# A change to a kernel

A Trainium2 kernel in Tile for eight cores. Each change is traced through the code before it is run; then its result is given, and at the end why.

## The inputs

From the reference program:

~~~python
kernel_name = 'mk_vit_tower_d1_tok_img1024_r4_202159'
~~~

The reference program's inputs, by name, type and shape, before any split over the cores:

~~~text
x: bfloat16 [64, 3, 96, 96]
L0_tok_ln1_g: bfloat16 [768]
L0_tok_ln1_b: bfloat16 [768]
L0_tok_W_proj: bfloat16 [768, 256]
L0_tok_b_proj: bfloat16 [256]
L0_tok_ln2_g: bfloat16 [256]
L0_tok_ln2_b: bfloat16 [256]
L0_tok_cls_token: bfloat16 [1, 1, 256]
L0_tok_pos_emb: bfloat16 [1, 37, 256]
L0_attn_Wq: bfloat16 [256, 256]
L0_attn_bq: bfloat16 [256]
L0_attn_Wk: bfloat16 [256, 256]
L0_attn_bk: bfloat16 [256]
L0_attn_Wv: bfloat16 [256, 256]
L0_attn_bv: bfloat16 [256]
L0_ffn_router_w: bfloat16 [256, 8]
L0_ffn_router_b: bfloat16 [8]
L0_ffn_w1: bfloat16 [8, 256, 1024]
L0_ffn_b1: bfloat16 [8, 1024]
L0_ffn_w2: bfloat16 [8, 1024, 256]
L0_ffn_b2: bfloat16 [8, 256]
L0_ffn_ln_g: bfloat16 [256]
L0_ffn_ln_b: bfloat16 [256]
~~~

## The kernel

This version passes the check below.

~~~python
from concourse import mybir
import concourse.bass as bass
from concourse.libnrt import PhysicalAddress
from concourse.replica_groups import get_dma_mask_from_physical, logical_to_physical_core_id
BF = mybir.dt.bfloat16
F16 = mybir.dt.float16
F32 = mybir.dt.float32
U32 = mybir.dt.uint32
AF = mybir.ActivationFunctionType
ALU = mybir.AluOpType
AX = mybir.AxisListType
ALLC = ("core_a", "core_b", "hbm")
G = [list(range(8))]
NT = 296
TW = [111, 111, 74]
TO = [0, 111, 222]
CAP = 444
EPS = 1e-5
def input_shard_spec():
    return {
        "x": (ALLC, None, None, None),
        "L0_ffn_w1": (ALLC, None, None),
        "L0_ffn_b1": (ALLC, None),
        "L0_ffn_w2": (ALLC, None, None),
        "L0_ffn_b2": (ALLC, None),
    }
def kernel(tc, ins, outs):
    nc = tc.nc
    V, S, P, T = nc.vector, nc.scalar, nc.gpsimd, nc.tensor
    out = outs[0]
    ins = {k: v[(slice(None),) * len(v.shape)] for k, v in ins.items()}
    ydr = nc.dram_tensor("ydr", [8 * NT, 256], BF)
    osrc = nc.dram_tensor("osrc", [8 * NT, 256], BF)
    with tc.sbuf_pool(name="cst", bufs=1) as cp, tc.sbuf_pool(name="wk", bufs=1) as wk, \
            tc.sbuf_pool(name="sm", bufs=1) as sm:
        xs = [cp.tile([96, 768], BF, name=f"xs{c}") for c in range(3)]
        W = cp.tile([128, 2, 3, 256], BF, name="W")
        gb = cp.tile([128, 2, 2, 3], BF, name="gb")
        rows = cp.tile([1, 4, 256], BF, name="rows")
        Wq = cp.tile([128, 2, 256], BF, name="Wq")
        Wk = cp.tile([128, 2, 256], BF, name="Wk")
        Wv = cp.tile([128, 2, 256], BF, name="Wv")
        bq = cp.tile([128, 2], BF, name="bq")
        bc = cp.tile([128, 6, 256], BF, name="bc")
        pos = cp.tile([111, 256], BF, name="pos")
        rw = cp.tile([128, 2, 8], BF, name="rw")
        rbb = cp.tile([128, 8], BF, name="rbb")
        w1 = cp.tile([128, 2, 1024], BF, name="w1")
        w2 = cp.tile([128, 8, 256], BF, name="w2")
        b1n = cp.tile([8, 128], BF, name="b1n")
        b2b = cp.tile([128, 256], BF, name="b2b")
        onesb = cp.tile([128, 512], BF, name="onesb")
        idb = cp.tile([128, 128], BF, name="idb")
        idh = cp.tile([128, 128], F16, name="idh")
        idf = cp.tile([128, 128], F32, name="idf")
        zc = cp.tile([128, 1], F32, name="zc")
        osm = cp.tile([128, 111], BF, name="osm")
        PT = wk.tile([128, 6, NT], BF, name="PT")
        SQ = wk.tile([128, 6, NT], BF, name="SQ")
        xw = [wk.tile([96, 6, 128], BF, name=f"xw{c}") for c in range(3)]
        epst = cp.tile([128, 1], F32, name="epst")
        mb = cp.tile([128, 1], F32, name="mb")
        zm = cp.tile([111, 111], BF, name="zm")
        amask = cp.tile([111, 111], BF, name="amask")
        g6 = cp.tile([128, 6], F32, name="g6")
        whi = [wk.tile([128, 257], BF, name=f"whi{c}") for c in range(6)]
        wlo = [wk.tile([128, 256], BF, name=f"wlo{c}") for c in range(6)]
        csB = cp.tile([128, 256], F32, name="csB")
        cc = cp.tile([128, 256], F32, name="cc")
        pb = cp.tile([111, 256], F32, name="pb")
        vals = cp.tile([2, 256], BF, name="vals")
        msk = cp.tile([2, 111], BF, name="msk")
        M = cp.tile([128, 2, 256], F16, name="M")
        ucol = cp.tile([128, 2], F32, name="ucol")
        WvT = cp.tile([128, 2, 256], BF, name="WvT")
        rws = cp.tile([128, 8], F32, name="rws")
        rwc = cp.tile([128, 2, 8], F32, name="rwc")
        b1T = cp.tile([128, 8], F32, name="b1T")
        psA = tc.psum_pool(name="psA", bufs=2)
        pa = psA.__enter__()
        def bank(shape, dt=F32, tag="b"):
            return pa.tile(shape, dt, tag=tag, bufs=1 if tag in ("c0", "wd") else 2, name="bk")
        def warm(pool_tile, n, w=512):
            for _ in range(n):
                T.matmul(pool_tile, onesb[:, 0:128], onesb[:, 0:w], start=True, stop=True)
        xin = ins["x"]
        sy = nc.sync
        KO = (0, 3, 1, 4, 2, 5)
        Wf = W[:].rearrange("p h c e -> p (h c) e")
        gcol = gb[:].rearrange("p a h c -> p a (h c)")
        def xload(eng, c):
            eng.dma_start(out=xs[c][:], in_=xin[:, c, :, :].rearrange("b (q i) w -> b q (i w)", i=8))
        def col(name, j):
            return ins[name].rearrange("(h p c) -> p h c", h=2, c=3)
        ms_ = tc.manual_schedule(engines={mybir.EngineType.PE, mybir.EngineType.Activation, mybir.EngineType.DVE,
                                          mybir.EngineType.Pool, mybir.EngineType.SP})
        ms_.__enter__()
        if True:
            xload(sy, 0)
            S.dma_start(out=W[:], in_=ins["L0_tok_W_proj"].rearrange("(h p c) e -> p h c e", h=2, c=3))
            sy.dma_start(out=gb[:, 0, :, :], in_=col("L0_tok_ln1_g", 0))
            xload(S, 1)
            xload(sy, 2)
            S.preload_act_table_set("natural_log_exp_and_others")
            sy.dma_start(out=gb[:, 1, :, :], in_=col("L0_tok_ln1_b", 1))
            sy.dma_start(out=vals[0:1, :], in_=ins["L0_tok_ln2_b"].unsqueeze(0))
            for b in range(3):
                sy.dma_start(out=pos[b * 37:(b + 1) * 37, :], in_=ins["L0_tok_pos_emb"][0, :, :])
            sy.dma_start(out=bc[:, 0, :], in_=ins["L0_tok_ln2_g"].partition_broadcast(128))
            sy.dma_start(out=Wq[:], in_=ins["L0_attn_Wq"].rearrange("(j p) h -> p j h", j=2))
            sy.dma_start(out=Wk[:], in_=ins["L0_attn_Wk"].rearrange("(j p) h -> p j h", j=2))
            sy.dma_start(out=Wv[:], in_=ins["L0_attn_Wv"].rearrange("(j p) h -> p j h", j=2))
            sy.dma_start(out=w1[:], in_=ins["L0_ffn_w1"][0, :, :].rearrange("(j p) h -> p j h", j=2))
            sy.dma_start(out=w2[:], in_=ins["L0_ffn_w2"][0, :, :].rearrange("(j p) o -> p j o", j=8))
            sy.dma_start(out=b1n[:], in_=ins["L0_ffn_b1"][0, :].rearrange("(j p) -> j p", j=8))
            sy.dma_start(out=bc[:, 2, :], in_=ins["L0_ffn_ln_g"].partition_broadcast(128))
            sy.dma_start(out=bc[:, 3, :], in_=ins["L0_ffn_ln_b"].partition_broadcast(128))
            V.memset(onesb[:], 1.0)
            V.memset(osm[:], 1.0 / 128.0)
            V.memset(zc[:], 0.0)
            V.memset(epst[:], EPS)
            V.memset(PT[:].rearrange("p k (b n) -> p k b n", b=8)[:, :, :, 0:1], 0.0)
            for c in range(6):
                V.memset(whi[c][:, 256:257], 1.0)
            P.affine_select(idb[:], onesb[:, 0:128], [[-1, 128]], ALU.is_equal, 0.0, base=0, channel_multiplier=1)
            P.dma_start(out=rows[:, 0, :], in_=ins["L0_tok_b_proj"].unsqueeze(0))
            P.dma_start(out=vals[1:2, :], in_=ins["L0_tok_cls_token"][0, 0, :].unsqueeze(0))
            P.dma_start(out=bq[:], in_=ins["L0_attn_bq"].rearrange("(j p) -> p j", j=2))
            P.dma_start(out=rw[:], in_=ins["L0_ffn_router_w"].rearrange("(j p) e -> p j e", j=2))
            for b in range(3):
                P.affine_select(mb[:], zc[:] if b == 0 else mb[:], [[0, 1]], ALU.not_equal, -1e4, base=-37 * b, channel_multiplier=1)
            wb = bank([128, 512], tag="wd")
            warm(wb[:], 5)
            pps = []
            def reorder(c):
                V.tensor_copy(xw[c][:].rearrange("p w (i j) -> p w i j", i=8),
                              xs[c][:].rearrange("p (i w j) -> p w i j", i=8, w=6))
            def transp(c):
                pp = bank([128, 6, 96], BF, tag=("c0", "c1", "c1")[c])
                for w in range(6):
                    T.transpose(pp[:, w, :], xw[c][:, w, :], idb[0:96, 0:96])
                pps.append(pp)
            def patch(c, s):
                src = pps[c][:].rearrange("p w (b h s) -> p s b h w", b=8, s=2)[:, s]
                dst = PT[:, s * 3 + c, :].rearrange("p (b n) -> p b n", b=8)[:, :, 1:37].rearrange("p b (h w) -> p b h w", h=6)
                S.copy(dst, src)
            def mkhi(q):
                V.tensor_scalar(whi[q][:, 0:256], Wf[:, q, :], g6[:, q:q + 1], None, ALU.mult)
            def mklo(q):
                V.scalar_tensor_tensor(wlo[q][:], Wf[:, q, :], g6[:, q:q + 1], whi[q][:, 0:256], ALU.mult, ALU.subtract)
            def square(q):
                S.activation(SQ[:, q, :], PT[:, q, :], AF.Square)
            reorder(0)
            V.tensor_copy(idh[:], idb[:])
            V.tensor_copy(idf[:], idb[:])
            transp(0)
            warm(wb[:, 0:256], 5, 256)
            patch(0, 0)
            patch(0, 1)
            V.tensor_copy(g6[:], gb[:, 0, :, :].rearrange("p h c -> p (h c)"))
            mkhi(0)
            mkhi(3)
            reorder(1)
            transp(1)
            warm(wb[:, 0:256], 3, 256)
            square(0)
            patch(1, 0)
            patch(1, 1)
            reorder(2)
            transp(2)
            warm(wb[:, 0:256], 2, 256)
            mkhi(1)
            mkhi(4)
            square(3)
            mkhi(2)
            mkhi(5)
            patch(2, 0)
            patch(2, 1)
            for q in KO:
                mklo(q)
            for q in (1, 4, 2, 5):
                square(q)
            aps = []
            csp = bank([128, 2, 256])
            def proj(t):
                n, o = TW[t], TO[t]
                ap_ = bank([111, 260], tag=f"c{t}")
                for i, q in enumerate(KO):
                    T.matmul(ap_[0:n, 0:257], PT[:, q, o:o + n], whi[q][:], start=(i == 0), stop=False)
                if t == 0:
                    for k in range(6):
                        T.matmul(csp[:, 0, :], gcol[:, 0, k:k + 1].to_broadcast([128, 128]), Wf[:, k, :], start=(k == 0), stop=(k == 5))
                for i, q in enumerate(KO):
                    T.matmul(ap_[0:n, 0:256], PT[:, q, o:o + n], wlo[q][:], start=False, stop=(i == 5))
                for i, q in enumerate(KO):
                    T.matmul(ap_[0:n, 258:259], SQ[:, q, o:o + n], onesb[:, 0:1], start=(i == 0), stop=(i == 5))
                aps.append(ap_)
            proj(0)
            S.mul(csB[:], csp[:, 0, :], -1.0 / 768.0)
            P.dma_start(out=rbb[:], in_=ins["L0_ffn_router_b"].partition_broadcast(128))
            P.dma_start(out=bc[:, 5, :], in_=ins["L0_attn_bv"].partition_broadcast(128))
            P.dma_start(out=b2b[:], in_=ins["L0_ffn_b2"][0, :].partition_broadcast(128))
            V.memset(msk[:], 1.0)
            mk3 = msk[:].rearrange("r (b n) -> r b n", b=3)
            P.affine_select(mk3[:, :, 1:37], mk3[:, :, 1:37], [[0, 3], [0, 36]], ALU.is_equal, 0.0, base=0, channel_multiplier=1)
            P.affine_select(mk3[:, :, 0:1], mk3[:, :, 0:1], [[0, 3], [0, 1]], ALU.is_equal, 0.0, base=-1, channel_multiplier=1)
            P.memset(zm[:], 0.0)
            P.affine_select(amask[:], zm[:], [[-37, 3], [0, 37]], ALU.is_ge, -1e30, base=0, channel_multiplier=1)
            P.affine_select(amask[:], amask[:], [[37, 3], [0, 37]], ALU.is_ge, -1e30, base=36, channel_multiplier=-1)
            P.affine_select(amask[:], amask[:], [[-1, 111]], ALU.not_equal, -1e30, base=0, channel_multiplier=1)
        h2 = [wk.tile([111, 256], F32, name=f"h2{t}") for t in range(3)]
        hb = [wk.tile([111, 256], F32, name=f"hb{t}") for t in range(3)]
        y = [wk.tile([111, 256], BF, name=f"y{t}") for t in range(3)]
        lg = sm.tile([111, 3, 8], F32, name="lg")
        V.memset(lg[:], 0.0)
        m8 = sm.tile([111, 3, 8], F32, name="m8")
        V.memset(m8[:], 0.0)
        xnT = [wk.tile([128, 2, 111], F16, name=f"xnT{t}") for t in range(3)]
        tT = [wk.tile([128, 2, 111], F16, name=f"tT{t}") for t in range(3)]
        def rstd(dst, var, n, mbias=None):
            l = sm.tile([111, 1], F32, tag="lnv", bufs=8, name="lnv")
            S.activation(l[0:n, :], var, AF.Ln, bias=epst[0:n, :])
            S.activation(dst, l[0:n, :], AF.Exp, scale=-0.5, bias=(mbias if mbias is not None else 0.0))
        ops, order = {}, []
        def add(name, eng, dur, deps, fn):
            ops[name] = (eng, dur, deps, fn)
            order.append(name)
        def chain(t):
            n, o = TW[t], TO[t]
            tag = f"c{t}"
            x = {}
            def A(name, eng, dur, deps, fn):
                add(f"{name}.{t}", eng, dur, [q if q in ops else f"{q}.{t}" for q in deps], fn)
            def small(nm, w):
                x[nm] = sm.tile([111, w], F32, name=f"{nm}_{t}")
                return x[nm][0:n, :]
            def big(nm, dt=F32, w=256):
                x[nm] = wk.tile([111, w], dt, name=f"{nm}_{t}")
                return x[nm][0:n, :]
            ms, mv, mv2, mv3 = small("ms", 3), small("mv", 3), small("mv2", 3), small("mv3", 3)
            st, st2, st3, ex = small("st", 6), small("st2", 6), small("st3", 6), small("ex", 3)
            l1, l2, l3, l4, nm = (small(f"l{i}", 1) for i in range(5))
            t1, z, u, h, hv = (big(f"{q}") for q in ("t1", "z", "u", "h", "hv"))
            xn, p, pT, v = big("xn", F16), big("p", F16, 111), big("pT", F16, 111), big("v", F16)
            h2T = wk.tile([128, 2, 111], F32, name=f"h2T_{t}")
            H2, Y = h2[t][0:n, :], y[t][0:n, :]
            ps = {}
            def ln(dst, var):
                return lambda: S.activation(dst, var, AF.Ln, bias=epst[0:n, :])
            def rs(dst, l, mbias=0.0):
                return lambda: S.activation(dst, l, AF.Exp, scale=-0.5, bias=mbias)
            if t:
                A("proj", "PE", 1.95, ["proj." + str(t - 1)], lambda: proj(t))
            A("ms0", "DVE", .13, ["proj"], lambda: V.tensor_scalar(ms[:, 0:1], aps[t][0:n, 256:257], aps[t][0:n, 256:257], 1.0 / 768.0 / 768.0, ALU.mult, ALU.mult))
            A("ms1", "DVE", .07, ["ms0"], lambda: V.scalar_tensor_tensor(ms[:, 1:2], aps[t][0:n, 258:259], 1.0 / 768.0, ms[:, 0:1], ALU.mult, ALU.subtract))
            A("t1", "DVE", .4, ["proj", "csB"], lambda: V.scalar_tensor_tensor(t1, csB[0:n, :], aps[t][0:n, 256:257], aps[t][0:n, 0:256], ALU.mult, ALU.add))
            A("ln1", "ACT", .19, ["ms1"], ln(l1, ms[:, 1:2]))
            A("rs1", "ACT", .12, ["ln1"], rs(ms[:, 2:3], l1))
            A("z", "DVE", .4, ["t1", "rs1", "cc"], lambda: V.scalar_tensor_tensor(z, t1, ms[:, 2:3], cc[0:n, :], ALU.mult, ALU.add))
            A("bn1", "DVE", .335, ["z"], lambda: V.bn_stats(st, z))
            A("ag1", "DVE", .075, ["bn1"], lambda: V.bn_aggr(mv[:, 0:2], st))
            A("ln2", "ACT", .19, ["ag1"], ln(l2, mv[:, 1:2]))
            A("rs2", "ACT", .19, ["ln2"], rs(mv[:, 2:3], l2, mb[0:n, :]))
            A("u", "DVE", .4, ["ag1"], lambda: V.scalar_tensor_tensor(u, z, mv[:, 0:1], bc[0:n, 0, :], ALU.subtract, ALU.mult))
            A("h", "DVE", .4, ["u", "rs2", "pb"], lambda: V.scalar_tensor_tensor(h, u, mv[:, 2:3], pb[0:n, :], ALU.mult, ALU.add))
            A("hv", "POOL", .65, ["h"], lambda: P.tensor_tensor(hv, h, bc[0:n, 5, :], ALU.add))
            A("bn2", "DVE", .335, ["h"], lambda: V.bn_stats(st2, h))
            A("ag2", "DVE", .075, ["bn2"], lambda: V.bn_aggr(mv2[:, 0:2], st2))
            A("ln3", "ACT", .19, ["ag2"], ln(l3, mv2[:, 1:2]))
            A("rs3", "ACT", .12, ["ln3"], rs(mv2[:, 2:3], l3))
            A("xn", "DVE", .33, ["h", "rs3"], lambda: V.tensor_scalar(xn, h, mv2[:, 0:1], mv2[:, 2:3], ALU.subtract, ALU.mult))
            def f():
                ps["xp"] = bank([128, 2, 112], F16, tag=tag)
                for j in range(2):
                    T.transpose(ps["xp"][:, j, 0:n], xn[:, j * 128:(j + 1) * 128], idh[0:n, 0:n])
            A("xp", "PE", .13, ["xn"], f)
            A("xnT", "ACT", .24, ["xp"], lambda: S.copy(xnT[t][:, :, 0:n], ps["xp"][:, :, 0:n]))
            def f():
                ps["tp"] = bank([128, 2, 111], tag=tag)
                for j in range(2):
                    for i in range(2):
                        T.matmul(ps["tp"][:, j, 0:n], M[:, i, j * 128:(j + 1) * 128], xnT[t][:, i, 0:n], start=(i == 0), stop=(i == 1))
            A("tp", "PE", .24, ["xnT", "M"], f)
            A("tT0", "ACT", .24, ["tp", "ucol"], lambda: S.activation(tT[t][:, 0, 0:n], ps["tp"][:, 0, 0:n], AF.Identity, scale=1.0 / 256.0, bias=ucol[:, 0:1]))
            A("tT1", "DVE", .25, ["tp", "ucol"], lambda: V.tensor_scalar(tT[t][:, 1, 0:n], ps["tp"][:, 1, 0:n], 1.0 / 256.0, ucol[:, 1:2], ALU.mult, ALU.add))
            def f():
                ps["sc"] = bank([111, 111], tag=tag)
                sc = ps["sc"][0:n, 0:n]
                T.matmul(sc, idb[0:n, 0:n], amask[0:n, 0:n], start=True, stop=False)
                for i in range(2):
                    T.matmul(sc, tT[t][:, i, 0:n], xnT[t][:, i, 0:n], start=False, stop=(i == 1))
            A("sc", "PE", .2, ["tT0", "tT1"], f)
            A("mx", "DVE", .18, ["sc"], lambda: V.tensor_reduce(ex[:, 0:1], ps["sc"][0:n, 0:n], AX.X, ALU.max, negate=True))
            A("p", "ACT", .33, ["mx"], lambda: S.activation(p[:, 0:n], ps["sc"][0:n, 0:n], AF.Exp, bias=ex[:, 0:1], accum_out=ex[:, 1:2]))
            def f():
                ps["v"] = bank([111, 256])
                for i in range(2):
                    T.matmul(ps["v"][0:n, :], xnT[t][:, i, 0:n], WvT[:, i, :], start=(i == 0), stop=(i == 1))
            A("vp", "PE", .28, ["sc", "WvT"], f)
            A("v", "ACT", .264, ["vp"], lambda: S.copy(v, ps["v"][0:n, :]))
            A("rc", "DVE", .075, ["p"], lambda: V.reciprocal(ex[:, 2:3], ex[:, 1:2]))
            def f():
                ps["pt"] = bank([111, 111], F16, tag=tag)
                T.transpose(ps["pt"][0:n, 0:n], p[:, 0:n], idh[0:n, 0:n])
            A("pt", "PE", .08, ["p"], f)
            A("pT", "DVE", .122, ["pt"], lambda: V.tensor_copy(pT[:, 0:n], ps["pt"][0:n, 0:n]))
            def f():
                ps["o"] = bank([111, 256], tag=tag)
                T.matmul(ps["o"][0:n, :], pT[:, 0:n], v, start=True, stop=True)
            A("o", "PE", .15, ["pT", "v"], f)
            A("h2", "DVE", .4, ["o", "rc", "hv"], lambda: V.scalar_tensor_tensor(H2, ps["o"][0:n, :], ex[:, 2:3], hv, ALU.mult, ALU.add))
            def f():
                ps["hp"] = bank([128, 2, 111], tag=tag)
                for j in range(2):
                    T.transpose(ps["hp"][:, j, 0:n], H2[:, j * 128:(j + 1) * 128], idf[0:n, 0:n])
            A("hp", "PE", .22, ["h2"], f)
            A("h2T", "ACT", .24, ["hp"], lambda: S.copy(h2T[:, :, 0:n], ps["hp"][:, :, 0:n]))
            A("bn3", "DVE", .335, ["h2"], lambda: V.bn_stats(st3, H2))
            A("ag3", "DVE", .075, ["bn3"], lambda: V.bn_aggr(mv3[:, 0:2], st3))
            A("ln4", "ACT", .19, ["ag3"], ln(l4, mv3[:, 1:2]))
            A("rs4", "ACT", .12, ["ln4"], rs(mv3[:, 2:3], l4))
            def f():
                ps["lp"] = bank([111, 8], tag=tag)
                for j in range(2):
                    T.matmul(ps["lp"][0:n, :], h2T[:, j, 0:n], rwc[:, j, :], start=(j == 0), stop=(j == 1))
            A("lp", "PE", .42, ["h2T", "rwc"], f)
            A("lg", "DVE", .14, ["lp", "rs4"], lambda: V.scalar_tensor_tensor(lg[0:n, t, :], ps["lp"][0:n, :], mv3[:, 2:3], rbb[0:n, :], ALU.mult, ALU.add))
            A("m8", "DVE", .08, ["lg"], lambda: V.max(m8[0:n, t, :], lg[0:n, t, :]))
            A("nm", "DVE", .07, ["rs4"], lambda: V.scalar_tensor_tensor(nm, mv3[:, 0:1], -1.0, mv3[:, 2:3], ALU.mult, ALU.mult))
            A("y", "ACT", .5, ["nm"], lambda: S.activation(Y, H2, AF.Identity, bias=nm, scale=mv3[:, 2:3]))
        add("proj.0", "PE", 0.0, [], lambda: None)
        add("csB", "ACT", 0.0, [], lambda: None)
        pp_ = {}
        def f():
            pp_["cc"] = bank([128, 256])
            for k in range(6):
                T.matmul(pp_["cc"][:], gcol[:, 1, k:k + 1].to_broadcast([128, 128]), Wf[:, k, :], start=(k == 0), stop=False)
            T.matmul(pp_["cc"][:], onesb[0:1, 0:128], rows[:, 0, :], start=False, stop=True)
        add("ccm", "PE", 1.0, [], f)
        add("cc", "ACT", .26, ["ccm"], lambda: S.copy(cc[:], pp_["cc"][:]))
        def f():
            pp_["M"] = bank([128, 2, 256])
            for i in range(2):
                for q in range(2):
                    T.matmul(pp_["M"][:, i, :], Wq[:, q, i * 128:(i + 1) * 128], Wk[:, q, :], start=(q == 0), stop=(q == 1))
        add("Mm", "PE", .5, ["pbm"], f)
        def f():
            pp_["pb"] = bank([111, 256])
            T.matmul(pp_["pb"][:], idb[0:111, 0:111], pos[:], start=True, stop=False)
            T.matmul(pp_["pb"][:], msk[:], vals[:], start=False, stop=True)
        add("pbm", "PE", .4, ["ccm"], f)
        add("pb", "ACT", .26, ["pbm"], lambda: S.copy(pb[:], pp_["pb"][:]))
        add("M", "ACT", .48, ["Mm"], lambda: S.copy(M[:], pp_["M"][:]))
        def f():
            pp_["u"] = bank([128, 2])
            for j in range(2):
                for q in range(2):
                    T.matmul(pp_["u"][:, j:j + 1], Wk[:, q, j * 128:(j + 1) * 128], bq[:, q:q + 1], start=(q == 0), stop=(q == 1))
        add("um", "PE", .15, ["vm"], f)
        add("ucol", "ACT", .06, ["um"], lambda: S.mul(ucol[:], pp_["u"][:], 1.0 / 256.0))
        def f():
            pp_["v"] = bank([128, 2, 256], BF)
            for j in range(2):
                for q in range(2):
                    T.transpose(pp_["v"][:, j, q * 128:(q + 1) * 128], Wv[:, q, j * 128:(j + 1) * 128], idb[:])
        add("vm", "PE", .3, ["Mm"], f)
        add("WvT", "ACT", .48, ["vm"], lambda: S.copy(WvT[:], pp_["v"][:]))
        def f():
            pp_["rw"] = bank([128, 8])
            for j in range(2):
                T.matmul(pp_["rw"][:], onesb[:, 0:128], rw[:, j, :], start=(j == 0), stop=(j == 1))
        add("rwm", "PE", .1, ["um"], f)
        add("rws", "DVE", .07, ["rwm"], lambda: V.tensor_scalar(rws[:], pp_["rw"][:], 1.0 / 256.0, None, ALU.mult))
        def f():
            for j in range(2):
                V.tensor_tensor(rwc[:, j, :], rw[:, j, :], rws[:], ALU.subtract)
        add("rwc", "DVE", .16, ["rws"], f)
        def f():
            pp_["b1"] = bank([128, 8], BF)
            T.transpose(pp_["b1"][:], b1n[:], idb[0:8, 0:8])
        add("b1m", "PE", .1, ["rwm"], f)
        add("b1T", "DVE", .07, ["b1m"], lambda: V.tensor_copy(b1T[:], pp_["b1"][:]))
        for t in range(3):
            chain(t)
        LAT = {"PE": .26, "ACT": .23, "DVE": .2, "POOL": .2}
        rank = {}
        def rk(name):
            if name not in rank:
                eng, dur, _, _ = ops[name]
                rank[name] = dur + max([LAT[eng] + rk(s) for s in order if name in ops[s][2]], default=0.0)
            return rank[name]
        for q in order:
            rk(q)
        began = {}
        done, free, todo, seq = {}, dict.fromkeys(LAT, 0.0), list(order), []
        while todo:
            best = None
            for q in todo:
                eng, dur, deps, fn = ops[q]
                if any(d not in done for d in deps):
                    continue
                ready = max([done[d] + LAT[ops[d][0]] - (.08 if ops[d][0] == eng else 0.0) for d in deps], default=0.0)
                start = max(ready, free[eng])
                key = (start, -rank[q])
                if best is None or key < best[0]:
                    best = (key, q, start)
            _, q, start = best
            eng, dur, _, _ = ops[q]
            began[q] = start
            done[q] = free[eng] = start + dur
            todo.remove(q)
            seq.append(q)
        last = 0.0
        for q in seq:
            if ops[q][0] == "PE":
                warm(wb[:, 0:256], max(0, int((began[q] - last - .3) / .131)), 256)
                last = done[q]
            ops[q][3]()
        ms_.__exit__(None, None, None)
        s12 = sm.tile([111, 3, 1], F32, name="s12")
        V.tensor_tensor(s12[:], m8[:, :, 0:1], m8[:, :, 1:2], ALU.add)
        d = sm.tile([111, 3, 8], F32, name="d")
        V.scalar_tensor_tensor(d[:], lg[:], 2.0, s12[:].to_broadcast([111, 3, 8]), ALU.mult, ALU.subtract)
        e1 = sm.tile([111, 3, 8], F32, name="e1")
        S.activation(e1[:], d[:], AF.Exp, scale=-1.0)
        mk = sm.tile([111, 3, 8], F32, name="mk")
        V.tensor_tensor(mk[:], lg[:], m8[:, :, 1:2].to_broadcast([111, 3, 8]), ALU.is_ge)
        V.tensor_scalar(e1[:], e1[:], 1.0, None, ALU.add)
        V.reciprocal(e1[:], e1[:])
        gt = sm.tile([111, 3, 8], F32, name="gt")
        V.tensor_tensor(gt[:], e1[:], mk[:], ALU.mult)
        GH = sm.tile([111, 3, 8, 2], F16, name="GH")
        V.tensor_copy(GH[:, :, :, 0:1], gt[:].unsqueeze(3))
        V.tensor_tensor(GH[:, :, :, 1:2], gt[:].unsqueeze(3), GH[:, :, :, 0:1], ALU.subtract)
        gp = bank([16, 3, 112], F16)
        for t in range(3):
            n, o = TW[t], TO[t]
            T.transpose(gp[:, t, 0:n], GH[0:n, t, :, :].rearrange("p e h -> p (e h)"), idh[0:n, 0:n])
        XS = sm.tile([16, NT], F16, name="XS")
        V.tensor_copy(XS[:, 0:222].rearrange("p (t n) -> p t n", t=2), gp[:, 0:2, 0:111])
        V.tensor_copy(XS[:, 222:296], gp[:, 2, 0:74])
        X = sm.tile([16, NT], F16, name="X")
        with tc.collective(replica_groups=G, shared_outs=[ydr[:, :], X[:]], sems=4) as cc1:
            yv = ydr[:, :].rearrange("(R n) f -> R n f", R=8)
            ii = []
            i1 = cc1.remote_dma_broadcast_einops(X[:], XS[:], remote_sem=cc1.sems[0], rearrange="R (S a) f -> S (R a) f")
            for t in range(3):
                n, o = TW[t], TO[t]
                ii.append(cc1.remote_dma_broadcast_einops(yv[:, o:o + n, :], y[t][0:n, :], remote_sem=cc1.sems[1 + t], repeat="R p f -> S R p f"))
            cc1.wait_inc(cc1.sems[0], i1, acquire=[X[:]])
            for t in range(3):
                cc1.wait_inc(cc1.sems[1 + t], ii[t], acquire=[ydr[:, :]])
        psA.__exit__(None, None, None)
        on16 = cp.tile([16, 2, 4, 32], F16, name="on16")
        P.memset(on16[:], 1.0)
        sel = cp.tile([16, 2, 128], F16, name="sel")
        for i in range(2):
            P.affine_select(sel[:, i, :], on16[:, i, :, :], [[-4, 4], [0, 32]], ALU.is_ge, 0.0, base=-2 * i, channel_multiplier=1)
            P.affine_select(sel[:, i, :], sel[:, i, :], [[4, 4], [0, 32]], ALU.is_ge, 0.0, base=2 * i + 1, channel_multiplier=-1)
        SS = [2.0 ** -5, 2.0 ** -10, 2.0 ** -15, 2.0 ** -20]
        DL = 2.0 ** -23
        selF = cp.tile([128, 32], F32, name="selF")
        selJ = cp.tile([128, 2, 32], F16, name="selJ")
        V.tensor_reduce(selF[:], idf[:].rearrange("p (q j) -> p j q", q=4), AX.X, ALU.add)
        P.tensor_copy(selJ[:, 0, :], selF[:])
        P.tensor_scalar(selJ[:, 1, :], selF[:], 0.5, None, ALU.mult)
        jrow = cp.tile([128, 32], F32, name="jrow")
        P.iota(jrow[:], [[1, 32]], base=0, channel_multiplier=0, allow_small_or_imprecise_dtypes=True)
        jj = cp.tile([128, 32], F32, name="jj")
        P.tensor_tensor(jj[:], selF[:], jrow[:], ALU.mult)
        pidx = cp.tile([128, 1], F32, name="pidx")
        V.tensor_reduce(pidx[:], jj[:], AX.X, ALU.add)
        IN = [cp.tile([128, 34], F32, name=f"IN{r}") for r in range(5)]
        for r in range(4):
            V.memset(IN[r][:, 0:32], SS[r])
            if r < 3:
                P.tensor_scalar(IN[r][:, 33:34], pidx[:], SS[r + 1] - SS[r], SS[r + 1] - SS[r], ALU.mult, ALU.add)
            else:
                P.tensor_scalar(IN[r][:, 33:34], pidx[:], -SS[r], None, ALU.mult)
        P.tensor_scalar(IN[0][:, 32:33], pidx[:], SS[0], DL, ALU.mult, ALU.add)
        U = cp.tile([111, 111], BF, name="U")
        P.affine_select(U[:], onesb[0:111, 0:111], [[1, 111]], ALU.is_gt, 0.0, base=0, channel_multiplier=-1)
        io = cp.tile([111, 111, 12], F16, name="io")
        P.iota(io[:], [[1, 111], [0, 12]], base=-55, channel_multiplier=0, allow_small_or_imprecise_dtypes=True)
        k4 = cp.tile([111, 4], F32, name="k4")
        P.iota(k4[:], [[1, 4]], base=0, channel_multiplier=0, allow_small_or_imprecise_dtypes=True)
        val = cp.tile([111, 24, 3], F32, name="val")
        P.iota(val[:, :, 0:1].rearrange("p (t r) o -> p t r o", t=3), [[3, 3], [8, 8], [0, 1]], base=0, channel_multiplier=0, allow_small_or_imprecise_dtypes=True)
        P.iota(val[:, :, 1:2], [[0, 24], [0, 1]], base=0, channel_multiplier=1, allow_small_or_imprecise_dtypes=True)
        comb = cp.tile([12, 8], F16, name="comb")
        P.memset(comb[:], 0.0)
        P.affine_select(comb[:, 0:4], comb[:, 0:4], [[-3, 4]], ALU.not_equal, 37.0, base=0, channel_multiplier=1)
        P.affine_select(comb[:, 0:4], comb[:, 0:4], [[-3, 4]], ALU.not_equal, 1.0, base=-1, channel_multiplier=1)
        P.affine_select(comb[:, 4:8], comb[:, 4:8], [[-3, 4]], ALU.not_equal, 1.0, base=-2, channel_multiplier=1)
        zt = cp.tile([128, 592], BF, name="zt")
        P.memset(zt[:], 0.0)
        sy.dma_start(
            out=osrc[:, :].rearrange("n f -> (n f)").rearrange("(r p f) -> p r f", r=8, p=128),
            in_=zt[:].unsqueeze(1).to_broadcast([128, 8, 592]))
        xt = sm.tile([111, 3, 8, 2], F16, name="xt")
        P.memset(xt[:], 0.0)
        V2 = sm.tile([111, 24], F32, name="V2")
        offs = sm.tile([111, 25], F32, name="offs")
        V.memset(offs[:], -55.0)
        z24 = cp.tile([111, 24], F32, name="z24")
        V.memset(z24[:], 0.0)
        for t in range(3):
            n = TW[t]
            P.tensor_tensor(hb[t][0:n, :], h2[t][0:n, :], bc[0:n, 3, :], ALU.add)
        mpe = tc.manual_schedule(engines={mybir.EngineType.PE})
        mpe.__enter__()
        psD = tc.psum_pool(name="psD", bufs=1)
        wd = psD.__enter__().tile([128, 512], F32, name="wd")
        def hot(n, w=256):
            for _ in range(n):
                T.matmul(wd[:, 0:w], onesb[:, 0:128], onesb[:, 0:w], start=True, stop=True)
        with tc.psum_pool(name="psV", bufs=1) as pv, tc.psum_pool(name="psW", bufs=2) as pw:
            VA = pv.tile([128, 512], F32, name="VA")
            VB = pv.tile([128, 512], F32, name="VB")
            cps = pv.tile([128, 34], F32, name="cps")
            V.memset(cps[:], -1.0)
            hot(4)
            for i in range(2):
                T.matmul((VA, VB)[i][:, 0:NT], sel[:, i, :], X[:], start=True, stop=True)
            xtp = pw.tile([111, 3, 16], F16, tag="w", name="xtp")
            for t in range(3):
                n, o = TW[t], TO[t]
                T.transpose(xtp[0:n, t, :], X[:, o:o + n], idh[0:16, 0:16])
            jA = wk.tile([128, NT], BF, name="jA")
            jB = wk.tile([128, NT], BF, name="jB")
            jC = wk.tile([128, 34], BF, name="jC")
            for r in range(4):
                thr = IN[r][:, 32:33]
                cnt = sm.tile([128, 2], F16, tag="cnt", bufs=2, name="cnt")
                V.tensor_scalar(jA[:], VA[:, 0:NT], thr, 0.0, ALU.is_le, ALU.add, accum_out=cnt[:, 0:1])
                with nc.allow_low_precision(reason="counts up to 296 are exact in fp16"):
                    S.activation(jB[:], VB[:, 0:NT], AF.Sign, scale=-1.0, bias=thr, accum_out=cnt[:, 1:2])
                hot(3)
                for i in range(2):
                    T.matmul(cps[:, 0:32], cnt[:, i:i + 1].to_broadcast([128, 128]), selJ[:, i, :], start=(i == 0), stop=(i == 1))
                V.scalar_tensor_tensor(jC[:], cps[:], 8 * NT - 4 * NT / 2 - CAP - 0.6, IN[r][:], ALU.is_lt, ALU.mult, accum_out=IN[r + 1][:, 32:33])
                if r == 0:
                    for t0, t1, n in ((0, 2, 111), (2, 3, 74)):
                        V.tensor_copy(xt[0:n, t0:t1, :, :].rearrange("p t r h -> p t (r h)"), xtp[0:n, t0:t1, :])
                    V.tensor_tensor(V2[:].rearrange("p (t r) -> p t r", t=3), xt[:, :, :, 0:1].squeeze(3), xt[:, :, :, 1:2].squeeze(3), ALU.add)
                    P.tensor_copy(val[:, :, 2:3], V2[:].unsqueeze(2))
            thr = IN[4][:, 32:33]
            hot(2)
            mm = sm.tile([111, 24], BF, name="mm")
            V.tensor_scalar(mm[:], V2[:], thr[0:111, :], None, ALU.is_gt)
            ep = pw.tile([111, 2, 24], F32, tag="w", name="ep")
            T.matmul(ep[:, 0, :], onesb[0:111, 0:111], mm[:], start=True, stop=True)
            T.matmul(ep[:, 1, :], U[:], mm[:], start=True, stop=True)
            vm = sm.tile([111, 24, 3], F32, name="vm")
            P.tensor_tensor(vm[:], val[:], mm[:].unsqueeze(2).to_broadcast([111, 24, 3]), ALU.mult)
            V.tensor_tensor_scan(offs[:, 1:25], ep[:, 0, :], z24[:], -55.0, ALU.add, ALU.add)
            slot = sm.tile([111, 24], F32, name="slot")
            V.tensor_tensor(slot[:], offs[:, 0:24], ep[:, 1, :], ALU.add)
            hi = sm.tile([111, 24], mybir.dt.int32, name="hi")
            V.tensor_scalar(hi[:], slot[:], 1.0 / 111.0, None, ALU.mult)
            lo = sm.tile([111, 24], F16, name="lo")
            V.scalar_tensor_tensor(lo[:], hi[:], -111.0, slot[:], ALU.mult, ALU.add)
            B = sm.tile([111, 24, 4], F32, name="B")
            V.tensor_tensor(B[:], hi[:].unsqueeze(2).to_broadcast([111, 24, 4]), k4[:].unsqueeze(1).to_broadcast([111, 24, 4]), ALU.is_equal)
            D = sm.tile([111, 24, 4, 3], F16, name="D")
            P.tensor_tensor(D[:], B[:].unsqueeze(3).to_broadcast([111, 24, 4, 3]), vm[:].unsqueeze(2).to_broadcast([111, 24, 4, 3]), ALU.mult)
            A = [wk.tile([111, 111, 12], F16, name=f"A{i}") for i in range(2)]
            for i in range(2):
                V.tensor_tensor(A[i][:], io[:], lo[:, i * 12:(i + 1) * 12].unsqueeze(1).to_broadcast([111, 111, 12]), ALU.is_equal)
            hot(9)
            rp = pw.tile([12, 111], F32, tag="w", name="rp")
            for c in range(24):
                T.matmul(rp[:], D[:, c, :, :].rearrange("p k v -> p (k v)"), A[c // 12][:, :, c % 12], start=(c == 0), stop=(c == 23))
            Rt = sm.tile([12, 111], F16, name="Rt")
            V.tensor_copy(Rt[:], rp[:])
            rq = pw.tile([111, 2, 4], F32, tag="w", name="rq")
            T.matmul(rq[:].rearrange("p a k -> p (a k)"), Rt[:], comb[:], start=True, stop=True)
            gidx = sm.tile([111, 4], U32, name="gidx")
            V.tensor_copy(gidx[:], rq[:, 0, :])
            R = sm.tile([111, 4], F32, name="R")
            V.tensor_copy(R[:], rq[:, 1, :])
            emp = sm.tile([111, 4], F32, name="emp")
            V.tensor_scalar(emp[:], R[:], 0.0, 100000.0, ALU.is_le, ALU.mult)
            sidx = sm.tile([111, 4], U32, name="sidx")
            V.tensor_tensor(sidx[:], gidx[:], emp[:], ALU.add)
        recv = [wk.tile([111, 8, 256], BF, name=f"recv{t}") for t in range(3)]
        with tc.psum_pool(name="psE", bufs=2) as pe, tc.psum_pool(name="psH", bufs=3) as ph:
            xg = []
            for k in range(4):
                g = wk.tile([111, 256], BF, name=f"xg{k}")
                P.indirect_dma_start(out=g[:], out_offset=None, in_=ydr[:, :],
                                     in_offset=bass.IndirectOffsetOnAxis(ap=gidx[:, k:k + 1], axis=0))
                xg.append(g)
            scat, xinTs, hTs, oos = [], [], [], []
            def xpose(k):
                xinT = wk.tile([128, 2, 111], BF, name=f"xinT{k}")
                tp = pe.tile([128, 2, 112], BF, tag="tp", bufs=2, name="tp")
                for j in range(2):
                    T.transpose(tp[:, j, 0:111], xg[k][:, j * 128:(j + 1) * 128], idb[0:111, 0:111])
                V.tensor_copy(xinT[:], tp[:, :, 0:111])
                xinTs.append(xinT)
                hTs.append(wk.tile([128, 8, 111], BF, name=f"hT{k}"))
            def ffn2(g):
                k, jh = g // 8, g % 8
                if jh == 0:
                    oo = pe.tile([111, 256], F32, tag="oo", bufs=2, name="oo")
                    oos.append(oo)
                    T.matmul(oo[:], osm[:], b2b[:], start=True, stop=False)
                T.matmul(oos[k][:], hTs[k][:, jh, :], w2[:, jh, :], start=False, stop=(jh == 7))
                if jh == 7:
                    oe = wk.tile([111, 256], BF, name=f"oe{k}")
                    V.tensor_scalar(oe[:], oos[k][:], R[:, k:k + 1], None, ALU.mult)
                    si = P.indirect_dma_start(out=osrc[:, :], out_offset=bass.IndirectOffsetOnAxis(ap=sidx[:, k:k + 1], axis=0),
                                              in_=oe[:], in_offset=None, bounds_check=8 * NT - 1, oob_is_err=False)
                    for q in scat:
                        tc.declare_no_dep(si.ins, q.ins, reason="disjoint token rows")
                    scat.append(si)
            hot(27)
            xpose(0)
            hot(5)
            for g in range(32):
                k, jh = g // 8, g % 8
                if jh == 5 and k < 3:
                    xpose(k + 1)
                hps = ph.tile([128, 512], F32, tag="h", name="hps")
                for j in range(2):
                    T.matmul(hps[:, 0:111], w1[:, j, jh * 128:(jh + 1) * 128], xinTs[k][:, j, :], start=(j == 0), stop=(j == 1))
                gelu = S.activation(hTs[k][:, jh, :], hps[:, 0:111], AF.Gelu, bias=b1T[:, jh:jh + 1])
                if g >= 3:
                    ffn2(g - 3)
            for g in range(29, 32):
                ffn2(g)
            hot(36)
            mpe.__exit__(None, None, None)
        psD.__exit__(None, None, None)
        with tc.collective(replica_groups=G, shared_outs=[r[:] for r in recv], sems=3) as cc2:
            ov = osrc[:, :].rearrange("(S n) f -> S n f", S=8)
            ii = []
            for t in range(3):
                n, o = TW[t], TO[t]
                ii.append(cc2.remote_dma_broadcast_einops(recv[t][0:n, :, :], ov[:, o:o + n, :], remote_sem=cc2.sems[t], rearrange="R S p f -> S p R f"))
            for t in range(3):
                cc2.wait_inc(cc2.sems[t], ii[t], acquire=[recv[t][:]])
        pre = S.preload_act_table_set("natural_log_exp_and_others")
        tc.add_manual_dep(pre.ins, gelu.ins.name, mybir.DependencyInfo(mybir.DependencyClass.NoSync, mybir.DependencyReason.DATA), reason="table after the last gelu")
        res = [wk.tile([111, 256], BF, name=f"res{t}") for t in range(3)]
        fin = [wk.tile([111, 8, 256], BF, name=f"fin{t}") for t in range(3)]
        with tc.psum_pool(name="psF", bufs=1) as pf:
            fps = []
            for t in range(3):
                n = TW[t]
                fp = pf.tile([111, 256], F32, name=f"fp{t}")
                for r in range(8):
                    T.matmul(fp[0:n, :], idb[0:n, 0:n], recv[t][0:n, r, :], start=(r == 0), stop=(r == 7))
                fps.append(fp)
            st4 = [sm.tile([111, 6], F32, name=f"st4_{t}") for t in range(3)]
            mv4 = [sm.tile([111, 3], F32, name=f"mv4_{t}") for t in range(3)]
            u4 = [wk.tile([111, 256], F32, name=f"u4_{t}") for t in range(3)]
            def stats(t):
                V.bn_stats(st4[t][0:TW[t], :], fps[t][0:TW[t], :])
            def aggr(t):
                n = TW[t]
                V.bn_aggr(mv4[t][0:n, 0:2], st4[t][0:n, :])
                rstd(mv4[t][0:n, 2:3], mv4[t][0:n, 1:2], n)
            def center(t):
                n = TW[t]
                V.scalar_tensor_tensor(u4[t][0:n, :], fps[t][0:n, :], mv4[t][0:n, 0:1], bc[0:n, 2, :], ALU.subtract, ALU.mult)
            def norm(t):
                n = TW[t]
                V.scalar_tensor_tensor(res[t][0:n, :], u4[t][0:n, :], mv4[t][0:n, 2:3], hb[t][0:n, :], ALU.mult, ALU.add)
            with tc.manual_schedule(engines={mybir.EngineType.DVE}):
                for f, t in ((stats, 0), (aggr, 0), (center, 0), (stats, 1), (norm, 0), (aggr, 1), (center, 1), (stats, 2), (norm, 1),
                             (aggr, 2), (center, 2), (norm, 2)):
                    f(t)
        outv = out[:, :, :].rearrange("(R b) n f -> R (b n) f", R=8)
        with tc.collective(replica_groups=G, shared_outs=[f[:] for f in fin], sems=3, stream="fin") as cc3:
            for arm in tc.SwitchCoreId([mybir.EngineType.Pool, mybir.EngineType.SP, mybir.EngineType.Activation]):
                r = arm.logical % 8
                def phys(k):
                    return logical_to_physical_core_id(arm.logical - r + k, arm.node_id_4)
                root = PhysicalAddress.from_phys(phys(0), node_id=arm.node_id_4)
                for t in range(3 if r else 0):
                    n = TW[t]
                    cc3.remote_dma(fin[t][0:n, r, :], res[t][0:n, :], remote_sem=cc3.sems[t], pid=root.pnc, routing_id=root.rid,
                                   dma_engine_mask=get_dma_mask_from_physical(arm.pa.phys, phys(0)))
                if r == 0:
                    total = sum(get_dma_mask_from_physical(phys(k), phys(0)).bit_count() for k in range(1, 8))
                    cc3.wait_entry_barrier(synchronizes=[f[:] for f in fin])
                    for t in range(3):
                        n, o = TW[t], TO[t]
                        P.dma_start(out=outv[0, o:o + n, :], in_=res[t][0:n, :])
                    for t in range(3):
                        n, o = TW[t], TO[t]
                        cc3.wait_inc(cc3.sems[t], total, acquire=[fin[t][:]])
                        (sy, S, sy)[t].dma_start(out=outv[1:8, o:o + n, :].rearrange("R p f -> p R f"), in_=fin[t][0:n, 1:8, :])
~~~

## The check

Each version is built for the chip and then run in the instruction-level simulator with its race detector on. The run must end, and the outputs must be finite and agree with the reference within bounds. A version can fail by a data race, a semaphore race, a deadlock, NaN or inf, wrong values, a read of memory that it has not written, or a refusal by the build. The simulator fills memory that was never written with NaN and refuses most reads of bytes that still belong to an earlier tile. Tile gives a tile its slot at its first write; tiles of one tag take their slots in the order in which the code first writes them, while other ready work may be reordered; a deadlock over slots is found when the kernel is built.

## Change 1, to the kernel above

~~~diff
--- before.py
+++ after.py
@@ -16,6 +16,15 @@
 TO = [0, 111, 222]
 CAP = 444
 EPS = 1e-5
+ORDER = (
+    "proj.0 ccm ms0.0 csB t1.0 proj.1 ms1.0 ln1.0 cc rs1.0 z.0 bn1.0 ag1.0 ln2.0 rs2.0 u.0 pbm pb ms0.1 ms1.1 proj.2 t1.1 h.0 ln1.1 rs1.1 z.1 hv.0 bn2.0 "
+    "bn1.1 ms0.2 ms1.2 ln1.2 rs1.2 ag2.0 ln3.0 ag1.1 ln2.1 rs2.1 t1.2 u.1 z.2 bn1.2 rs3.0 xn.0 Mm vm ag1.2 h.1 WvT xp.0 u.2 bn2.1 M um rwm ln2.2 rs2.2 h.2 "
+    "ucol xnT.0 tp.0 ag2.1 ln3.1 bn2.2 ag2.2 tT1.0 b1m b1T hv.1 tT0.0 sc.0 hv.2 rs3.1 xn.1 xp.1 ln3.2 rws vp.0 rs3.2 xn.2 xp.2 xnT.1 tp.1 mx.0 p.0 pt.0 v.0 "
+    "tT1.1 rwc xnT.2 tp.2 rc.0 tT0.1 sc.1 tT0.2 mx.1 pT.0 o.0 h2.0 tT1.2 sc.2 mx.2 vp.1 vp.2 p.1 rc.1 hp.0 v.2 pt.1 pT.1 p.2 pt.2 bn3.0 v.1 o.1 pT.2 o.2 "
+    "h2T.0 rc.2 lp.0 ag3.0 ln4.0 rs4.0 h2.1 hp.1 h2T.1 h2.2 hp.2 bn3.1 lp.1 h2T.2 lp.2 bn3.2 ag3.1 ln4.1 ag3.2 ln4.2 rs4.1 lg.0 m8.0 lg.1 rs4.2 lg.2 m8.1 "
+    "m8.2 nm.0 nm.1 y.1 nm.2 y.2 y.0 "
+).split()
+SWAP = ['pT.0', 'tT0.0', 'tT0.1', 'tT0.2', 'tT1.0', 'tT1.1', 'tT1.2', 'v.2', 'xnT.2']
 def input_shard_spec():
     return {
         "x": (ALLC, None, None, None),
@@ -223,8 +232,17 @@
             S.activation(dst, l[0:n, :], AF.Exp, scale=-0.5, bias=(mbias if mbias is not None else 0.0))
         ops, order = {}, []
         def add(name, eng, dur, deps, fn):
+            if name in SWAP:
+                eng = "ACT" if eng == "DVE" else "DVE"
             ops[name] = (eng, dur, deps, fn)
             order.append(name)
+        def copy(name, out, in_):
+            S.copy(out, in_) if ops[name][0] == "ACT" else V.tensor_copy(out, in_)
+        def affine(name, out, in_, scale, bias):
+            if ops[name][0] == "ACT":
+                S.activation(out, in_, AF.Identity, scale=scale, bias=bias)
+            else:
+                V.tensor_scalar(out, in_, scale, bias, ALU.mult, ALU.add)
         def chain(t):
             n, o = TW[t], TO[t]
             tag = f"c{t}"
@@ -274,15 +292,15 @@
                 for j in range(2):
                     T.transpose(ps["xp"][:, j, 0:n], xn[:, j * 128:(j + 1) * 128], idh[0:n, 0:n])
             A("xp", "PE", .13, ["xn"], f)
-            A("xnT", "ACT", .24, ["xp"], lambda: S.copy(xnT[t][:, :, 0:n], ps["xp"][:, :, 0:n]))
+            A("xnT", "ACT", .24, ["xp"], lambda: copy(f"xnT.{t}", xnT[t][:, :, 0:n], ps["xp"][:, :, 0:n]))
             def f():
                 ps["tp"] = bank([128, 2, 111], tag=tag)
                 for j in range(2):
                     for i in range(2):
                         T.matmul(ps["tp"][:, j, 0:n], M[:, i, j * 128:(j + 1) * 128], xnT[t][:, i, 0:n], start=(i == 0), stop=(i == 1))
             A("tp", "PE", .24, ["xnT", "M"], f)
-            A("tT0", "ACT", .24, ["tp", "ucol"], lambda: S.activation(tT[t][:, 0, 0:n], ps["tp"][:, 0, 0:n], AF.Identity, scale=1.0 / 256.0, bias=ucol[:, 0:1]))
-            A("tT1", "DVE", .25, ["tp", "ucol"], lambda: V.tensor_scalar(tT[t][:, 1, 0:n], ps["tp"][:, 1, 0:n], 1.0 / 256.0, ucol[:, 1:2], ALU.mult, ALU.add))
+            A("tT0", "ACT", .24, ["tp", "ucol"], lambda: affine(f"tT0.{t}", tT[t][:, 0, 0:n], ps["tp"][:, 0, 0:n], 1.0 / 256.0, ucol[:, 0:1]))
+            A("tT1", "DVE", .25, ["tp", "ucol"], lambda: affine(f"tT1.{t}", tT[t][:, 1, 0:n], ps["tp"][:, 1, 0:n], 1.0 / 256.0, ucol[:, 1:2]))
             def f():
                 ps["sc"] = bank([111, 111], tag=tag)
                 sc = ps["sc"][0:n, 0:n]
@@ -297,13 +315,13 @@
                 for i in range(2):
                     T.matmul(ps["v"][0:n, :], xnT[t][:, i, 0:n], WvT[:, i, :], start=(i == 0), stop=(i == 1))
             A("vp", "PE", .28, ["sc", "WvT"], f)
-            A("v", "ACT", .264, ["vp"], lambda: S.copy(v, ps["v"][0:n, :]))
+            A("v", "ACT", .264, ["vp"], lambda: copy(f"v.{t}", v, ps["v"][0:n, :]))
             A("rc", "DVE", .075, ["p"], lambda: V.reciprocal(ex[:, 2:3], ex[:, 1:2]))
             def f():
                 ps["pt"] = bank([111, 111], F16, tag=tag)
                 T.transpose(ps["pt"][0:n, 0:n], p[:, 0:n], idh[0:n, 0:n])
             A("pt", "PE", .08, ["p"], f)
-            A("pT", "DVE", .122, ["pt"], lambda: V.tensor_copy(pT[:, 0:n], ps["pt"][0:n, 0:n]))
+            A("pT", "DVE", .122, ["pt"], lambda: copy(f"pT.{t}", pT[:, 0:n], ps["pt"][0:n, 0:n]))
             def f():
                 ps["o"] = bank([111, 256], tag=tag)
                 T.matmul(ps["o"][0:n, :], pT[:, 0:n], v, start=True, stop=True)
@@ -314,7 +332,7 @@
                 for j in range(2):
                     T.transpose(ps["hp"][:, j, 0:n], H2[:, j * 128:(j + 1) * 128], idf[0:n, 0:n])
             A("hp", "PE", .22, ["h2"], f)
-            A("h2T", "ACT", .24, ["hp"], lambda: S.copy(h2T[:, :, 0:n], ps["hp"][:, :, 0:n]))
+            A("h2T", "ACT", .24, ["hp"], lambda: copy(f"h2T.{t}", h2T[:, :, 0:n], ps["hp"][:, :, 0:n]))
             A("bn3", "DVE", .335, ["h2"], lambda: V.bn_stats(st3, H2))
             A("ag3", "DVE", .075, ["bn3"], lambda: V.bn_aggr(mv3[:, 0:2], st3))
             A("ln4", "ACT", .19, ["ag3"], ln(l4, mv3[:, 1:2]))
@@ -383,35 +401,15 @@
         for t in range(3):
             chain(t)
         LAT = {"PE": .26, "ACT": .23, "DVE": .2, "POOL": .2}
-        rank = {}
-        def rk(name):
-            if name not in rank:
-                eng, dur, _, _ = ops[name]
-                rank[name] = dur + max([LAT[eng] + rk(s) for s in order if name in ops[s][2]], default=0.0)
-            return rank[name]
-        for q in order:
-            rk(q)
-        began = {}
-        done, free, todo, seq = {}, dict.fromkeys(LAT, 0.0), list(order), []
-        while todo:
-            best = None
-            for q in todo:
-                eng, dur, deps, fn = ops[q]
-                if any(d not in done for d in deps):
-                    continue
-                ready = max([done[d] + LAT[ops[d][0]] - (.08 if ops[d][0] == eng else 0.0) for d in deps], default=0.0)
-                start = max(ready, free[eng])
-                key = (start, -rank[q])
-                if best is None or key < best[0]:
-                    best = (key, q, start)
-            _, q, start = best
-            eng, dur, _, _ = ops[q]
-            began[q] = start
-            done[q] = free[eng] = start + dur
-            todo.remove(q)
-            seq.append(q)
+        began, done, free = {}, {}, dict.fromkeys(LAT, 0.0)
+        assert sorted(ORDER) == sorted(order)
+        for q in ORDER:
+            eng, dur, deps, fn = ops[q]
+            ready = max([done[d] + LAT[ops[d][0]] - (.08 if ops[d][0] == eng else 0.0) for d in deps], default=0.0)
+            began[q] = max(ready, free[eng])
+            done[q] = free[eng] = began[q] + dur
         last = 0.0
-        for q in seq:
+        for q in ORDER:
             if ops[q][0] == "PE":
                 warm(wb[:, 0:256], max(0, int((began[q] - last - .3) / .131)), 256)
                 last = done[q]
~~~

### Trace

1. The hunks, in order.
 - `ORDER` and `SWAP`: two module constants holding a fixed issue order and nine op names.
 - `add` flips ACT and DVE for names in `SWAP`. New helpers `copy` and `affine` choose the engine from `ops[name][0]`.
 - `xnT`, `tT0`, `tT1` call the helpers. They read PSUM tags c0/c1/c2 and write `xnT[t]`, `tT[t]`.
 - `v` and `pT` call the helpers. They read tags b and c*, and write `v`, `pT`.
 - `h2T` calls `copy`, but no `h2T` name is in `SWAP`.
 - The rank code and greedy list scheduler go. `ORDER` is walked instead, giving `began` (warm counts) and the emission order. This touches all tags of `pa`: b (2 slots), c0 (1), c1 (2), c2 (2), wd (1), 8 banks in all, unchanged.

2. Does `assert sorted(ORDER) == sorted(order)` hold? A chain registers ms0 ms1 t1 ln1 rs1 z bn1 ag1 ln2 rs2 u h hv bn2 ag2 ln3 rs3 xn xp xnT tp tT0 tT1 sc mx p vp v rc pt pT o h2 hp h2T bn3 ag3 ln4 rs4 lp lg m8 nm y, which is 44 names, plus `proj` for t = 1, 2. Ticking off `.0`, `.1` and `.2` in `ORDER` finds each once; for example `hv.1` after `b1T`, `hv.2` after `sc.0`, `rc.2` after `h2T.0`. The globals proj.0 csB ccm cc Mm pbm pb M um ucol vm WvT rwm rws rwc b1m b1T are also each there once. The assert holds.

3. Is `ORDER` topological? If not, `done[d]` raises a KeyError.
 - First stretch: `proj.0 ccm ms0.0 csB t1.0` has t1.0 after proj.0 and csB; `cc rs1.0 z.0` meets z's three dependencies; `u.0 pbm pb` precedes `h.0`, with `rs2.0` earlier.
 - Chain 1: `ln1.1 rs1.1 z.1` follow t1.1; `ag1.1 ln2.1 rs2.1 t1.2 u.1` then `h.1`.
 - Chain 2: `rs1.2` and `t1.2` precede `z.2`; `ln2.2 rs2.2 h.2` follow `u.2`.
 - Middle: `rs3.0 xn.0`, `Mm vm`, `WvT`, `xp.0`, `M um rwm`, `ucol xnT.0 tp.0` put M before tp.0 and ucol before tT1.0. `tT1.0 … tT0.0 sc.0` is right; `vp.0` follows sc.0 and WvT.
 - `tT1.1 … tT0.1 sc.1`, `tT0.2 … tT1.2 sc.2`, `vp.1 vp.2 p.1`, with mx.1 and mx.2 earlier than p.1 and p.2.
 - `pT.0 o.0 h2.0`: v.0, rc.0 and hv.0 all stand earlier. `v.1 o.1 pT.2 o.2` has v.2 earlier.
 - End: lp.0 follows h2T.0 and rwc; `rs4.1 lg.0 m8.0 lg.1 rs4.2 lg.2` has lp.0 to lp.2 earlier; each y follows its nm.
 No dependency is violated.

4. Do the listed dependencies miss a real producer that the old order supplied by luck? `vp` reads xnT, which sc (its dependency) follows. `y` reads H2 and mv3; nm follows rs4, ag3, bn3, h2. `m8` reads lg. `hv` reads `bc[:,5]`, loaded earlier in the code. `mx` and `p` read `ps["sc"]`, and the Python dictionary entry is created when sc is emitted, which precedes both. `aps[t]` is indexed by append order: proj.0, proj.1, proj.2 stay in that sequence. Closed.

5. Can a single-slot tag block? Tag c0 holds pp, ap_0, xp.0, tp.0, sc.0, pt.0, o.0, hp.0, lp.0. A new tile is safe when every reader of the old one is earlier in the global order.
 - xp.0 after ms0.0, ms1.0, t1.0: yes.
 - tp.0 after xnT.0: yes. sc.0 after tT1.0 and tT0.0: yes.
 - pt.0 after mx.0 and p.0: `mx.0 p.0 pt.0`. o.0 after pT.0. hp.0 after h2.0. lp.0 after h2T.0. All hold.

6. Tags c1 and c2 have two slots. For c1 the sequence is pps[1], pps[2], ap_1, xp.1, tp.1, sc.1, pt.1, o.1, hp.1, lp.1. tp.1 needs ap_1 read by ms0.1, ms1.1, t1.1, all early. sc.1 needs xnT.1; pt.1 needs tT1.1 and tT0.1; o.1 needs mx.1 and p.1; hp.1 needs pT.1; lp.1 needs h2.1. All precede. For c2: ap_2, xp.2, tp.2 (after t1.2), sc.2 (after xnT.2), pt.2 (after tT1.2), o.2 (after p.2), hp.2 (after pT.2), lp.2 (after h2.2). All precede.

7. Tag b, two slots, is the suspicious one: csp, cc, pb, M, v, u, rw, b1, vp.0, vp.1, vp.2, then gp.
 - pbm needs csp read by `S.mul(csB…)`, emitted earlier. Mm needs `cc`; vm needs `pb`: earlier.
 - um and rwm take the slots of M and v: `WvT` and `M` precede `um rwm`.
 - b1m is emitted while `rws` is still ahead. Does it need rw's slot? u's slot is free, since `ucol` stands before b1m. Only one live tile, rw, remains.
 - vp.0 follows both `b1T` and `rws`. vp.1 and vp.2 need two slots; v.0 and b1T are both earlier, so both are free. `v.2` before `v.1` is harmless, since each has its own slot.
 - gp comes after all of them.

8. Could in-order engines still deadlock? Every data producer and every slot-freeing reader precedes its dependant in one common emission order (steps 3 to 7), so each engine's queue is a subsequence of an acyclic order. The first op not yet issued in that order always has its waits satisfiable. No cycle.

9. Are the swapped operands legal? `xnT.2` and `v.2` become `V.tensor_copy` from PSUM fp16 and fp32 to SBUF fp16; tT0 becomes `V.tensor_scalar` with fp32 `ucol[:, 0:1]`; `pT.0` becomes `S.copy`; tT1 becomes Identity with bias `ucol[:, 1:2]`. The Trainium skill's page "PSUM — Partial Sum Buffer" lets VectorE and ScalarE read PSUM of any dtype at element alignment. All outputs are SBUF, so the narrow PSUM write rule is not met, and each VectorE op has only one PSUM tensor input. Both helpers compute x·scale + bias, so the values agree.

10. Does a swap put two engines on one bank at once? tT0 and tT1 read the same tp bank from DVE and ACT, as a pair with exchanged engines. That skill page counts reads against reads as a collision, so something must order them. Tile's bank-level dependencies serialize two engines on the same bank of a tensor, which covers this pair and also mx then p.

11. Activation tables: Identity and Copy join Ln and Exp. "ScalarE: Activation LUTs" says cheap functions such as copy and identity are in every set, and a load is placed where one is needed. Closed.

12. The warm counts: `max(0, int(...))` uses `began`, filled for every op. They write only `wb`, in its own bank, on PE, and nobody reads it. A different count alters timing only. Name lookups: `copy(f"h2T.{t}", …)` finds its key, and `t` is the chain's parameter, so late binding is safe. `rank` and `seq` have no remaining use.

13. Forecast: no fault stands. The riskiest new access is b1m's write into tag b while rw is unread; the `ucol` that precedes `b1m` in `ORDER` frees the other slot. The version should pass.

Verdict before the run: it passes the check (chance of passing: 94 in 100).

### Result

The version passed the check.

## Why change 1 passed

A near version deadlocked:

~~~text
concourse.bass_interp.DeadlockException: Deadlock detected!
Tile bk_497 (needed by I-498, InstMatmult from kernel.py::376) is waiting for a slot of tag 'b' of pool 'psA' (bufs=2); all of that tag's slots are held by bk_486, bk_492.
If the tiles on a line above must be live at the same time, raise bufs= for their tag or give some of them another tag.
Core 0, ins I-499, InstMatmult from kernel.py::376 deadlocked waiting for instruction I-498, InstMatmult from kernel.py::376 to start in instruction I-499
Core 0, ins I-500, InstMatmult from kernel.py::376 deadlocked waiting for instruction I-499, InstMatmult from kernel.py::376 to start in instruction I-500
[cut]
~~~

From that version to this one:

~~~diff
--- before.py
+++ after.py
@@ -18,12 +18,12 @@
 EPS = 1e-5
 ORDER = (
-    "proj.0 ccm ms0.0 ms1.0 csB ln1.0 rs1.0 proj.1 t1.0 cc z.0 bn1.0 ag1.0 ln2.0 u.0 ms0.1 ms1.1 t1.1 rs2.0 pbm pb h.0 hv.0 ln1.1 rs1.1 z.1 proj.2 bn2.0 "
-    "bn1.1 ms0.2 ag1.1 ms1.2 ln1.2 rs1.2 ag2.0 Mm t1.2 vm um ln2.1 u.1 z.2 rwm rws ln3.0 bn1.2 rs3.0 xn.0 b1m ag1.2 ucol rs2.1 h.1 xp.0 M u.2 hv.1 bn2.1 "
-    "WvT ln2.2 rs2.2 xnT.0 tp.0 h.2 ag2.1 ln3.1 bn2.2 tT0.0 tT1.0 sc.0 rs3.1 ag2.2 ln3.2 xn.1 xp.1 mx.0 rs3.2 xn.2 p.0 xnT.1 rwc hv.2 rc.0 vp.0 v.0 xp.2 "
-    "xnT.2 pt.0 pT.0 tp.1 tT0.1 tT1.1 o.0 tp.2 tT1.2 tT0.2 sc.1 vp.1 mx.1 p.1 sc.2 vp.2 pt.1 v.1 h2.0 hp.0 mx.2 p.2 pt.2 bn3.0 ag3.0 pT.1 v.2 rc.1 rc.2 "
-    "pT.2 o.1 h2.1 o.2 h2.2 h2T.0 lp.0 ln4.0 hp.1 bn3.1 rs4.0 bn3.2 h2T.1 hp.2 ag3.1 h2T.2 ln4.1 ag3.2 ln4.2 rs4.1 lg.0 m8.0 rs4.2 lp.1 lg.1 lp.2 lg.2 m8.1 "
-    "m8.2 nm.1 nm.0 nm.2 y.2 b1T y.1 y.0 "
+    "proj.0 ccm ms0.0 csB t1.0 proj.1 ms1.0 ln1.0 cc rs1.0 z.0 bn1.0 ag1.0 ln2.0 rs2.0 u.0 pbm pb ms0.1 ms1.1 proj.2 t1.1 h.0 ln1.1 rs1.1 z.1 hv.0 bn2.0 "
+    "bn1.1 ms0.2 ms1.2 ln1.2 rs1.2 ag2.0 ln3.0 ag1.1 ln2.1 rs2.1 t1.2 u.1 z.2 bn1.2 rs3.0 xn.0 Mm vm ag1.2 h.1 WvT xp.0 u.2 bn2.1 M um rwm ln2.2 rs2.2 h.2 "
+    "ucol xnT.0 tp.0 ag2.1 ln3.1 bn2.2 ag2.2 tT1.0 b1m b1T hv.1 tT0.0 sc.0 hv.2 rs3.1 xn.1 xp.1 ln3.2 rws vp.0 rs3.2 xn.2 xp.2 xnT.1 tp.1 mx.0 p.0 pt.0 v.0 "
+    "tT1.1 rwc xnT.2 tp.2 rc.0 tT0.1 sc.1 tT0.2 mx.1 pT.0 o.0 h2.0 tT1.2 sc.2 mx.2 vp.1 vp.2 p.1 rc.1 hp.0 v.2 pt.1 pT.1 p.2 pt.2 bn3.0 v.1 o.1 pT.2 o.2 "
+    "h2T.0 rc.2 lp.0 ag3.0 ln4.0 rs4.0 h2.1 hp.1 h2T.1 h2.2 hp.2 bn3.1 lp.1 h2T.2 lp.2 bn3.2 ag3.1 ln4.1 ag3.2 ln4.2 rs4.1 lg.0 m8.0 lg.1 rs4.2 lg.2 m8.1 "
+    "m8.2 nm.0 nm.1 y.1 nm.2 y.2 y.0 "
 ).split()
-SWAP = []
+SWAP = ['pT.0', 'tT0.0', 'tT0.1', 'tT0.2', 'tT1.0', 'tT1.1', 'tT1.2', 'v.2', 'xnT.2']
 def input_shard_spec():
     return {
~~~

The easiest place to break is tag `b` of `psA`, with two slots. Its tiles are first written in the order csp, cc, pb, M, v, u, rw, b1, then the `vp` tiles, then gp. After `Mm` and `vm`, both slots hold unread tiles, so `um` needs `WvT` or `M` to have drained one. The line that ensures this is the `ORDER` stretch `Mm vm ag1.2 h.1 WvT xp.0 u.2 bn2.1 M um rwm`: both copies come before `um` and `rwm`.

The near version had `Mm t1.2 vm um`, and further on `ucol`, then `M`, then `WvT`. All three are ScalarE ops in a manually ordered queue, and none is in `SWAP`. `um` waits for a slot that only `M` or `WvT` frees. Both stand behind `ucol`, which waits for `um`. That is a cycle.

The message gives the rule and the state: a tile of tag 'b' (`bufs=2`) is waiting, with `bk_486` and `bk_492` holding the slots. Line 376, counted back from the hunk header that puts `for t in range(3):` before `chain(t)` at line 401, is the matmul of `um`, so `bk_497` is the u tile. The holders are then M and v, the two tiles of the tag written just before it and not yet read. The id gaps fit: four matmuls plus `t1.2`, then four transposes.

On a chip. No chip run of this version is shown, and a pass in the simulator leaves that open.

The trace in hindsight. The forecast was right. Step 7 decided it with "`WvT` and `M` precede `um rwm`", and that is the ordering whose absence deadlocked the near version. Recounted: 44 chain names, 8 banks (2+1+2+2+1), two slots for `b`; after `um rwm` the later `ucol` frees u before `b1m`, and `rws` and `b1T` precede `vp.0`. No step of the slot argument is false. Step 9's "Both helpers compute x·scale + bias" is true only of the two branches of `affine`; `copy` applies no scale or bias, and its two branches agree as plain copies. Step 13 ranks `b1m` as the riskiest access; the near run points to `um` instead, though the `b1m` reading itself is correct. The result settles the doubts on slot order, engine swaps and bank sharing for the checker only.

To carry over. When a fixed issue order replaces a computed one, walk each PSUM tag's tiles in first-write order and check that enough readers stand before each new tile. Where one does not, see whether the freeing reader queues, on its in-order engine, behind an op that needs the waiting tile.
